# A change to a kernel

A Trainium2 kernel in Tile for eight cores. Each change is traced through the code before it is run; then its result is given, and at the end why.

## The inputs

From the reference program:

~~~python
kernel_name = 'mk_recurrent_d1_jaxref_r8_e8dd9a'
~~~

The reference program's inputs, by name, type and shape, before any split over the cores:

~~~text
L0_attn_x: bfloat16 [2, 2048, 128]
L0_attn_time_decay: bfloat16 [16, 1]
L0_attn_time_first: bfloat16 [16, 1]
L0_attn_time_mix: bfloat16 [1, 1, 128]
L0_attn_Wk: bfloat16 [128, 128]
L0_attn_Wv: bfloat16 [128, 128]
L0_attn_Wr: bfloat16 [128, 128]
L0_attn_Wo: bfloat16 [128, 128]
L0_ffn_Wg: bfloat16 [128, 8]
L0_ffn_bg: bfloat16 [8]
L0_ffn_W1: bfloat16 [8, 128, 512]
L0_ffn_b1: bfloat16 [8, 512]
L0_ffn_W2: bfloat16 [8, 512, 128]
L0_ffn_b2: bfloat16 [8, 128]
~~~

## The kernel

This version passes the check below.

~~~python
import functools
import concourse.bass as bass
from concourse import mybir
from concourse.libnrt import (
    PhysicalAddress,
    get_dma_mask_from_physical,
    logical_to_physical_core_id,
)
from concourse.masks import make_identity
BF = mybir.dt.bfloat16
F16 = mybir.dt.float16
F32 = mybir.dt.float32
U32 = mybir.dt.uint32
POOL = mybir.EngineType.Pool
SP = mybir.EngineType.SP
AF = mybir.ActivationFunctionType
OP = mybir.AluOpType
AX = mybir.AxisListType
NT = 512
CAP = 112
STEP = CAP + 1
def input_shard_spec():
    return {}
@functools.cache
def phys_of(parity):
    return [logical_to_physical_core_id(lg, parity, trn_type="TRN2") for lg in range(128)]
def route(arm, rank):
    base = arm.logical - arm.logical % 8
    dst = phys_of(arm.node_id_4 & 1)[base + rank]
    pa = PhysicalAddress.from_phys(dst)
    return pa.pnc, pa.rid, get_dma_mask_from_physical(arm.pa.phys, dst)
def arriving(arm, senders):
    base = arm.logical - arm.logical % 8
    phys = phys_of(arm.node_id_4 & 1)
    return sum(
        bin(get_dma_mask_from_physical(phys[base + r], arm.pa.phys)).count("1")
        for r in senders
    )
def kernel(tc, ins, outs):
    ctx = [
        tc.sbuf_pool(name="sb", bufs=1),
        tc.sbuf_pool(name="wk", bufs=2),
        tc.psum_pool(name="ps", bufs=1),
        tc.manual_schedule(),
    ]
    sb, wk, ps, _ = (c.__enter__() for c in ctx)
    Kernel(tc, ins, outs[0], sb, wk, ps).run()
    for c in reversed(ctx):
        c.__exit__(None, None, None)
def flat(ap):
    return ap.rearrange("p a b -> p (a b)")
IOK = dict(allow_small_or_imprecise_dtypes=True)
B48 = [128, 4, 8]
class Kernel:
    def __init__(self, tc, ins, out, sb, wk, ps):
        self.tc, self.ins, self.out, self.sb, self.wk, self.ps = tc, ins, out, sb, wk, ps
        self.nc = tc.nc
    def T(self, name, shape, dt=BF):
        return self.sb.tile(shape, dt, name=name)
    def bank(self, name, tag, shape, dt=F32):
        return self.ps.tile(shape, dt, name=name, tag=tag, bufs={"tr": 2, "sm": 1, "big": 5}[tag])
    def run(self):
        tc, nc, ins, T = self.tc, self.nc, self.ins, self.T
        V, A, G = nc.vector, nc.scalar, nc.gpsimd
        x = ins["L0_attn_x"]
        td, tf, tmix = (ins["L0_attn_time_" + n] for n in ("decay", "first", "mix"))
        Wg, bg, W1, b1, W2, b2 = (ins["L0_ffn_" + n] for n in ("Wg", "bg", "W1", "b1", "W2", "b2"))
        self.every = T("every", [128, 7, 4, 128])
        self.mine = T("mine", [128, 4, 128])
        self.carry = T("carry", [128, 2, 3], F32)
        self.edge = T("edge", [128, 2, 3], F32)
        self.zero1 = T("zero1", [128, 1], F32)
        self.xt = T("xt", [128, 5, 128])
        self.wg = T("wg", [128, 8])
        self.bgb = T("bgb", [128, 8])
        self.small = T("small", [128, 3])
        self.wall = T("wall", [128, 4, 128])
        self.w1 = T("w1", [128, 8, 512])
        self.w2 = T("w2", [128, 8, 4, 128])
        self.b1b = T("b1b", [128, 128])
        self.b2r = T("b2r", [128, 4, 128])
        self.onesb = T("onesb", [128, 512])
        self.oh = T("oh", [128, 128])
        self.cst = T("cst", [128, 2], F32)
        self.dp3 = T("dp3", [128, 3], F32)
        self.sdum = T("sdum", [128, 1], F32)
        self.ident = T("ident", [128, 128])
        xt, wall, small, ident = self.xt, self.wall, self.small, self.ident
        G.memset(self.carry[:], 0.0)
        G.memset(self.zero1[:], 0.0)
        V.memset(self.onesb[:].bitcast(U32), 0x3F803F80)
        V.memset(xt[:, 4, :].bitcast(U32), 0)
        V.memset(self.cst[:, 0:1], 1e-5)
        V.memset(self.cst[:, 1:2], 60.0)
        V.memset(self.b1b[:].bitcast(U32), 0)
        V.memset(self.oh[:].bitcast(U32), 0)
        V.memset(flat(self.b2r[:]).bitcast(U32), 0)
        V.memset(self.dp3[:, 0:1], 1.0)
        A.activation(self.sdum[:], self.cst[:, 1:2], AF.Sqrt)
        A.dma_start(out=self.wg[:], in_=Wg[:, :])
        for arm in tc.SwitchCoreId([SP], n=256):
            me = arm.logical % 8
            b, c = me // 4, me % 4
            nc.sync.dma_start(
                out=xt[:, 0:4, :],
                in_=x[b, c * NT : (c + 1) * NT, :].rearrange("(p j) d -> p j d", p=128),
            )
            if c:
                nc.sync.dma_start(out=xt[0:1, 4, :], in_=x[b, c * NT - 1 : c * NT, :])
        wn = ["L0_attn_" + n for n in ("Wk", "Wv", "Wr", "Wo")]
        for i in range(3):
            nc.sync.dma_start(out=wall[:, i, :], in_=ins[wn[i]][:, :])
        A.dma_start(out=self.bgb[:], in_=bg[:].unsqueeze(0).broadcast_to([128, 8]))
        make_identity(nc, ident[:])
        self.rev = T("rev", B48, F32)
        G.iota(self.rev[:], [[0, 4], [-1, 8]], base=8, channel_multiplier=0, **IOK)
        G.dma_start(out=small[:, 2:3], in_=tmix[0, 0, :].unsqueeze(1))
        G.dma_start(out=small[:, 0:1], in_=td[:, :].unsqueeze(1).broadcast_to([16, 8, 1]))
        G.dma_start(out=small[:, 1:2], in_=tf[:, :].unsqueeze(1).broadcast_to([16, 8, 1]))
        nc.sync.dma_start(out=self.w1[:, 0:4], in_=W1[0:4].rearrange("e d h -> d e h"))
        nc.sync.dma_start(
            out=self.b1b[:, 0:32].rearrange("p (e c) -> p e c", c=4),
            in_=b1[:, :].rearrange("e (p c) -> p e c", p=128),
        )
        for h in (0, 4):
            nc.sync.dma_start(
                out=self.w2[:, h : h + 4], in_=W2[h : h + 4].rearrange("e (p c) d -> p e c d", p=128)
            )
            if h == 0:
                nc.sync.dma_start(out=self.w1[:, 4:8], in_=W1[4:8].rearrange("e d h -> d e h"))
        nc.sync.dma_start(out=wall[:, 3, :], in_=ins[wn[3]][:, :])
        for j in range(4):
            nc.sync.dma_start(out=self.b2r[8 * j : 8 * j + 8, j, :], in_=b2[:, :])
        with tc.collective(
            replica_groups=[list(range(8))], shared_outs=[self.every[:], self.carry[:]], sems=4
        ) as cc:
            self.cc = cc
            self.main()
        o = self.out.rearrange("b (c p j) d -> p (b c) j d", p=128, j=4)
        for arm in tc.SwitchCoreId([SP], n=256):
            if arm.logical % 8 == 0:
                for h in (0, 2):
                    hs = slice(h, h + 2)
                    nc.sync.dma_start(out=o[:, 0, hs], in_=self.mine[:, hs])
                    nc.sync.dma_start(out=o[:, 1:, hs], in_=self.every[:, :, hs])
    def dummy(self, n, cols=512):
        p = self.bank("dum", "big", [128, 512])
        for _ in range(n):
            self.nc.tensor.matmul(p[:, 0:cols], self.onesb[:, 0:128], self.onesb[:, 0:cols])
    def send_edge(self, i):
        cc = self.cc
        for arm in self.tc.SwitchCoreId([POOL], n=256):
            me = arm.logical % 8
            g, c = me // 4 * 4, me % 4
            for dist in range(1, 4):
                to = (c + dist) % 4
                pnc, rid, mask = route(arm, g + to)
                cc.remote_dma(
                    self.carry[:, i, dist - 1 : dist],
                    self.edge[:, i, dist - 1 : dist] if to > c else self.zero1[:],
                    remote_sem=cc.sems[i],
                    pid=pnc,
                    routing_id=rid,
                    dma_engine_mask=mask,
                )
            cc.wait_inc(
                cc.sems[i],
                arriving(arm, [g + (c + d) % 4 for d in range(1, 4)]),
                acquire=[self.carry[:, i, :]],
            )
    def main(self):
        tc, nc, T, bank, dummy, cc = self.tc, self.nc, self.T, self.bank, self.dummy, self.cc
        V, A, G, PE = nc.vector, nc.scalar, nc.gpsimd, nc.tensor
        xt, wg, bgb, small, wall, b1b, b2r, onesb = (
            getattr(self, n) for n in "xt wg bgb small wall b1b b2r onesb".split()
        )
        ident, cst, sdum, dp3, edge, carry = (getattr(self, n) for n in "ident cst sdum dp3 edge carry".split())
        oh = self.oh[:, 0:32].rearrange("p (a b) -> p a b", b=8)
        lt = T("lt", [128, 128])
        G.affine_select(
            lt[:],
            onesb[:, 0:128],
            pattern=[[1, 128]],
            compare_op=OP.is_gt,
            fill=0.0,
            base=0,
            channel_multiplier=-1,
        )
        smf = T("smf", [128, 6], F32)
        etf, tm, tm1, ndec, D1 = (smf[:, i : i + 1] for i in range(1, 6))
        self.iota = iota = T("iota", [128, 8, CAP], F16)
        rev = self.rev
        self.est = est = T("est", B48, F32)
        self.pcol = T("pcol", [128, 8], F32)
        tio = T("tio", [128, 4, 128], F32)
        self.iden16 = T("iden16", [128, 128], F16)
        self.ones16 = T("ones16", [128, 128], F16)
        S = T("S", [128, 2, 1 + NT])
        G.iota(est[:], [[0, 4], [STEP, 8]], base=0, channel_multiplier=0, **IOK)
        V.memset(self.ones16[:], 1.0)
        V.memset(S[:, :, 0:1], 0.0)
        dummy(4)
        xTp = bank("xTp", "tr", [128, 4, 128], BF)
        xT = T("xT", [128, 4, 128])
        for j in range(4):
            PE.transpose(xTp[:, j, :], xt[:, j, :], ident[:])
        csp = bank("csp", "sm", [128, 8])
        PE.matmul(csp[:], onesb[:, 0:128], wg[:])
        dummy(3)
        wA = T("wA", [128, 3, 128])
        wB = T("wB", [128, 3, 128])
        st = T("st", [128, 5, 6], F32)
        mv = T("mv", [128, 5, 2], F32)
        wgc = T("wgc", [128, 8], F32)
        ws = T("ws", [128, 3, 8])
        def stats(j):
            V.bn_stats(st[:, j, :], xt[:, j, :])
        def aggr(j):
            V.bn_aggr(mv[:, j, :], st[:, j, :])
        csn = T("csn", [128, 8], F32)
        zb = T("zb", [128, 32])
        V.memset(zb[:].bitcast(U32), 0)
        A.activation(csn[:], csp[:], AF.Copy, scale=-1.0 / 128)
        for h in (0, 2):
            A.copy(flat(xT[:, h : h + 2, :]), flat(xTp[:, h : h + 2, :]))
        G.tensor_tensor(wgc[:], csn[:], wg[:], OP.add)
        G.tensor_copy(ws[:, 0, :], wgc[:])
        G.iota(iota[:], [[STEP, 8], [1, CAP]], base=0, channel_multiplier=0, **IOK)
        G.tensor_copy(tm, small[:, 2:3])
        G.tensor_scalar(tm1, small[:, 2:3], -1.0, 1.0, OP.mult, OP.add)
        for j in range(5):
            stats(j)
        for j in range(5):
            aggr(j)
        V.tensor_tensor(wgc[:], wgc[:], ws[:, 0, :], OP.subtract)
        V.tensor_copy(ws[:, 1, :], wgc[:])
        V.tensor_tensor(ws[:, 2, :], wgc[:], ws[:, 1, :], OP.subtract)
        std = T("std", [128, 5], F32)
        rstd = T("rstd", [128, 5], F32)
        A.activation(std[:], mv[:, :, 1], AF.Sqrt, bias=cst[:, 0:1])
        nmr = T("nmr", [128, 2], F32)
        G.tensor_scalar(nmr[:], mv[:, 3:5, 0], -1.0, 0.0, OP.mult, OP.add)
        t0 = T("t0", B48, F32)
        t1 = T("t1", B48, F32)
        V.reciprocal(rstd[:], std[:])
        V.tensor_tensor(
            t0[:], bgb[:].unsqueeze(1).broadcast_to(B48), std[:, 0:4].unsqueeze(2).broadcast_to(B48), OP.mult
        )
        A.activation(sdum[:], cst[:, 0:1], AF.Exp)
        self.xn = xn = T("xn", [128, 5, 128])
        def norm(j):
            V.tensor_scalar(xn[:, j, :], xt[:, j, :], mv[:, j, 0:1], rstd[:, j : j + 1], OP.subtract, OP.mult)
        G.tensor_tensor(nmr[:], nmr[:], rstd[:, 3:5], OP.mult)
        for j in (3, 4):
            G.tensor_scalar(xn[:, j, :], xt[:, j, :], rstd[:, j : j + 1], nmr[:, j - 3 : j - 2], OP.mult, OP.add)
        gp = bank("gp", "sm", B48)
        PE.matmul(flat(gp[:]), onesb[:, 0:128], zb[:], start=True, stop=False)
        for i in range(3):
            for j in range(4):
                PE.matmul(gp[:, j, :], xT[:, j, :], ws[:, i, :], start=False, stop=i == 2 and j == 3)
        wT = bank("wT", "tr", [128, 512], BF)
        for i in range(3):
            PE.transpose(wT[:, i * 128 : (i + 1) * 128], wall[:, i, :], ident[:])
        dummy(2)
        A.activation(flat(wA[:, 0:2, :]), wT[:, 0:256], AF.Copy, scale=tm)
        A.activation(flat(wB[:, 0:2, :]), wT[:, 0:256], AF.Copy, scale=tm1)
        mx = T("mx", [128, 4], F32)
        norm(0)
        V.tensor_tensor(t1[:], gp[:], t0[:], OP.add)
        norm(1)
        V.tensor_reduce(mx[:], t1[:], AX.X, OP.max)
        V.tensor_tensor(t1[:], t1[:], mx[:].unsqueeze(2).broadcast_to(B48), OP.is_equal)
        norm(2)
        V.tensor_tensor(t1[:], t1[:], rev[:], OP.mult)
        V.tensor_reduce(mx[:], t1[:], AX.X, OP.max)
        V.tensor_tensor(oh, t1[:], mx[:].unsqueeze(2).broadcast_to(B48), OP.is_equal)
        G.tensor_copy(self.iden16[:], ident[:])
        G.iota(self.pcol[:], [[STEP, 8]], base=0, channel_multiplier=1, **IOK)
        G.iota(tio[:], [[1, 4], [4, 128]], base=0, channel_multiplier=0, **IOK)
        xnTp = bank("xnTp", "tr", [128, 5, 128], BF)
        for j in range(5):
            PE.transpose(xnTp[:, j, :], xn[:, j, :], ident[:])
            if j < 4:
                dummy(2, 128)
        xnT = T("xnT", [128, 1 + NT])
        A.copy(xnT[:, 1:].rearrange("d (p j) -> d j p", j=4), xnTp[:, 0:4, :])
        A.copy(xnT[:, 0:1], xnTp[:, 4, 0:1])
        A.activation(smf[:, 0:2], small[:, 0:2], AF.Exp)
        A.activation(D1, smf[:, 0:1], AF.Exp, scale=-1.0)
        A.activation(dp3[:, 1:2], smf[:, 0:1], AF.Exp, scale=-512.0)
        A.activation(dp3[:, 2:3], smf[:, 0:1], AF.Exp, scale=-1024.0)
        G.tensor_scalar(ndec, smf[:, 0:1], -1.0, 0.0, OP.mult, OP.add)
        rk = bank("rk", "sm", [128, 5, 8])
        PE.matmul(flat(rk[:, 0:4, :]), lt[:], flat(oh), start=True, stop=False)
        for j in range(3):
            PE.matmul(
                rk[:, j + 1 : 4, :],
                onesb[:, 0:128],
                oh[:, j : j + 1, :].broadcast_to([128, 3 - j, 8]),
                start=False,
                stop=j == 2,
            )
        for j in range(4):
            PE.matmul(rk[:, 4, :], onesb[:, 0:128], oh[:, j, :], start=j == 0, stop=j == 3)
        slot = T("slot", [128, 4], F32)
        V.scalar_tensor_tensor(t1[:], rk[:, 0:4, :], float(CAP), est[:], OP.min, OP.add)
        V.tensor_tensor(t1[:], t1[:], oh, OP.mult)
        V.tensor_reduce(slot[:], t1[:], AX.X, OP.add)
        P = T("P", [128, 4, 8 * CAP])
        diag = T("diag", [128, 4, 128], F16)
        for j in range(4):
            self.onehot_slots(V, P, slot, j)
            self.diag_slot(diag, slot, j)
        most = T("most", [128, 1], mybir.dt.int32)
        V.tensor_reduce(most[:], rk[:, 4, :], AX.X, OP.max)
        dummy(3, 128)
        kvr = [None] * 3
        def project(i):
            p = bank("kvr%d" % i, "big", [128, NT])
            PE.matmul(p[:], wA[:, i, :], xnT[:, 1:], start=True, stop=False)
            PE.matmul(p[:], wB[:, i, :], xnT[:, 0:NT], start=False, stop=True)
            kvr[i] = p
        project(0)
        project(1)
        kt = T("kt", [128, NT], F32)
        self.bm = bm = T("bm", [128, 128])
        kk = T("kk", [128, 2, NT])
        er = T("er", [128, 4, 128], F32)
        dpow = T("dpow", [128, 4, 128], F32)
        b1T = bank("b1T", "big", [128, 128], BF)
        PE.transpose(b1T[:], b1b[:], ident[:])
        A.activation(kt[:], kvr[0][:], AF.Relu, bias=cst[:, 1:2], scale=-1.0)
        A.activation(kk[:, 1, :], kt[:], AF.Exp, bias=cst[:, 1:2], scale=-1.0)
        A.copy(bm[:], b1T[:])
        A.activation(wA[:, 2, :], wT[:, 256:384], AF.Copy, scale=tm)
        A.activation(wB[:, 2, :], wT[:, 256:384], AF.Copy, scale=tm1)
        xgp, srp = self.gather(P, diag)
        sr = T("sr", [128, 2, NT], F16)
        A.copy(sr[:, 0, :], srp[:])
        G.tensor_scalar(sr[:, 1, :], sr[:, 0, :], 1.0, float(-STEP), OP.mult, OP.add)
        xg = T("xg", [128, 8, CAP])
        hps = [None] * 8
        hT = [None] * 8
        for e in (0, 1):
            self.bias(hps, e)
        A.copy(flat(xg[:, 0:4, :]), xgp[0][:])
        A.copy(flat(xg[:, 4:8, :]), xgp[1][:])
        num = T("num", [128, 4, 128], F32)
        den = T("den", [128, 4, 128], F32)
        cer = T("cer", [128, 4, 128], F32)
        jm = lambda ap: ap.rearrange("p (t j) -> p j t", j=4)
        G.tensor_scalar(den[:], jm(kk[:, 1, :]), etf, 1e-16, OP.mult, OP.add)
        V.tensor_tensor(kk[:, 0, :], kk[:, 1, :], kvr[1][:], OP.mult)
        G.tensor_scalar(num[:], jm(kk[:, 0, :]), etf, 0.0, OP.mult, OP.add)
        for i in (1, 0):
            V.tensor_tensor_scan(S[:, i, 1:], D1.broadcast_to([128, NT]), kk[:, i, :], 0.0, OP.mult, OP.add)
            V.tensor_tensor(edge[:, i, :], dp3[:], S[:, i, NT : NT + 1].broadcast_to([128, 3]), OP.mult)
        self.send_edge(1)
        G.tensor_tensor(den[:], den[:], jm(S[:, 1, 0:NT]), OP.add)
        self.send_edge(0)
        G.tensor_tensor(num[:], num[:], jm(S[:, 0, 0:NT]), OP.add)
        Y = T("Y", [128, 8, 128])
        PT = T("PT", [128, 8, NT])
        yps = [None] * 4
        sin = T("sin", [128, 2], F32)
        woT = T("woT", [128, 128])
        rec = T("rec", [128, 4, 128], F32)
        rw = T("rw", [128, 4, 128])
        wT1, wT2 = (lambda e: self.l1(hps, hT, xg, e)), (lambda e: self.l2(hT, yps, Y, e))
        wT1(0)
        project(2)
        A.activation(er[:], jm(kvr[2][:]), AF.Tanh, scale=0.5)
        G.tensor_scalar(er[:], er[:], 1.0, 1.0, OP.mult, OP.add)
        wT1(1)
        self.bias(hps, 2)
        A.activation(dpow[:], tio[:], AF.Exp, scale=ndec)
        wT1(2)
        self.bias(hps, 3)
        for e in range(0, 8, 2):
            self.scatter_rows(V, PT, sr, e)
        ohTp = bank("ohTp", "sm", [128, 128], BF)
        PE.transpose(ohTp[:], self.oh[:], ident[:])
        ohT = T("ohT", [128, 128])
        for e in range(8):
            wT2(e)
            if e + 3 < 8:
                wT1(e + 3)
            if e + 4 < 8:
                self.bias(hps, e + 4)
            if e == 4:
                A.copy(ohT[:], ohTp[:])
        for i in (1, 0):
            V.tensor_reduce(sin[:, i : i + 1], carry[:, i, :], AX.X, OP.add)
            if i:
                V.scalar_tensor_tensor(den[:], dpow[:], sin[:, 1:2], den[:], OP.mult, OP.add)
        for h in (0, 2):
            hs = slice(h, h + 2)
            G.tensor_scalar(cer[:, hs], dpow[:, hs], sin[:, 0:1], 0.0, OP.mult, OP.add)
            G.tensor_tensor(num[:, hs], num[:, hs], cer[:, hs], OP.add)
            G.tensor_tensor(num[:, hs], num[:, hs], er[:, hs], OP.mult)
        V.reciprocal(rec[:, 0:2], den[:, 0:2])
        V.tensor_tensor(rw[:, 0:2, :], rec[:, 0:2, :], num[:, 0:2, :], OP.mult)
        V.reciprocal(rec[:, 2:4], den[:, 2:4])
        woTp = bank("woTp", "sm", [128, 128], BF)
        PE.transpose(woTp[:], wall[:, 3, :], ident[:])
        A.mul(woT[:], woTp[:], 0.5)
        yo = [bank("yo%d" % h, "big", [128, 2, 128]) for h in range(2)]
        for h in range(2):
            PE.matmul(flat(yo[h][:]), ohT[:], flat(b2r[:, 2 * h : 2 * h + 2, :]), start=True, stop=False)
        w = T("w", [128, 4, 128])
        sl = T("sl", [128, 4, 128], F32)
        A.activation(sdum[:], cst[:, 0:1], AF.Silu)
        for h in (0, 2):
            hs = slice(h, h + 2)
            if h:
                V.tensor_tensor(rw[:, hs, :], rec[:, hs, :], num[:, hs, :], OP.mult)
            self.scatter(yo, PT, Y, h // 2, True)
            sp = bank("sp%d" % h, "big", [128, 2, 128])
            for j in range(2):
                PE.matmul(sp[:, j, :], rw[:, h + j, :], woT[:])
            A.activation(sl[:, hs, :], yo[h // 2][:], AF.Silu)
            V.tensor_tensor(w[:, hs, :], sl[:, hs, :], sp[:], OP.mult)
            V.tensor_tensor(self.mine[:, hs, :], w[:, hs, :], xt[:, hs, :], OP.add)
            for arm in tc.SwitchCoreId([POOL], n=256):
                me = arm.logical % 8
                sem = cc.sems[2 + h // 2]
                if me == 0:
                    cc.wait_inc(sem, arriving(arm, range(1, 8)), acquire=[self.every[:, :, hs, :]])
                else:
                    pnc, rid, mask = route(arm, 0)
                    cc.remote_dma(
                        self.every[:, me - 1, hs, :],
                        self.mine[:, hs, :],
                        remote_sem=sem,
                        pid=pnc,
                        routing_id=rid,
                        dma_engine_mask=mask,
                    )
    def onehot_slots(self, eng, P, slot, j):
        eng.tensor_scalar(P[:, j, :], flat(self.iota[:]), slot[:, j : j + 1], None, OP.is_equal)
    def diag_slot(self, diag, slot, j):
        self.nc.gpsimd.tensor_scalar(diag[:, j, :], self.iden16[:], slot[:, j : j + 1], 0.0, OP.mult, OP.add)
    def gather(self, P, diag):
        xgp = [self.bank("xgp%d" % h, "big", [128, 4 * CAP]) for h in range(2)]
        for j in range(4):
            if j == 3:
                srp = self.slot_row(diag)
            for h in range(2):
                self.nc.tensor.matmul(
                    xgp[h][:],
                    self.xn[:, j, :],
                    P[:, j, 4 * CAP * h : 4 * CAP * (h + 1)],
                    start=j == 0,
                    stop=j == 3,
                )
        return xgp, srp
    def slot_row(self, diag):
        srp = self.bank("srp", "tr", [128, NT])
        for j in range(4):
            self.nc.tensor.matmul(srp[:, j * 128 : (j + 1) * 128], self.ones16[:], diag[:, j, :])
        return srp
    def scatter_rows(self, eng, PT, sr, e):
        eng.tensor_scalar(
            flat(PT[0:CAP, e : e + 2, :]), flat(sr[0:CAP]), self.pcol[0:CAP, e : e + 1], None, OP.is_equal
        )
    def bias(self, hps, e):
        hps[e] = self.bank("hp", "big", [128, 4, CAP])
        self.nc.tensor.matmul(
            hps[e][:],
            self.bm[:],
            self.ident[:, 4 * e : 4 * e + 4].unsqueeze(2).broadcast_to([128, 4, CAP]),
            start=True,
            stop=False,
        )
    def l1(self, hps, hT, xg, e):
        hp = hps[e]
        for c in range(4):
            self.nc.tensor.matmul(hp[:, c, :], self.w1[:, e, c::4], xg[:, e, :], start=False, stop=c == 3)
        hT[e] = self.wk.tile([128, 4, CAP], BF, name="hT", bufs=4)
        self.nc.scalar.activation(hT[e][:], hp[:], AF.Relu)
    def l2(self, hT, yps, Y, e):
        if e % 2 == 0:
            yps[e // 2] = self.bank("yp", "tr", [128, 2, 128])
        yp = yps[e // 2]
        for c in range(4):
            self.nc.tensor.matmul(yp[0:CAP, e % 2, :], hT[e][:, c, :], self.w2[:, e, c, :], start=c == 0, stop=c == 3)
        if e % 2:
            self.nc.scalar.copy(flat(Y[0:CAP, e - 1 : e + 1, :]), flat(yp[0:CAP]))
    def scatter(self, yo, PT, Y, h, last):
        for j in range(2):
            t = (2 * h + j) * 128
            for e in range(8):
                self.nc.tensor.matmul(
                    yo[h][:, j, :],
                    PT[0:CAP, e, t : t + 128],
                    Y[0:CAP, e, :],
                    start=False,
                    stop=last and e == 7 and j == 1,
                )
~~~

## The check

Each version is built for the chip and then run in the instruction-level simulator with its race detector on. The run must end, and the outputs must be finite and agree with the reference within bounds. A version can fail by a data race, a semaphore race, a deadlock, NaN or inf, wrong values, a read of memory that it has not written, or a refusal by the build. The simulator fills memory that was never written with NaN and refuses most reads of bytes that still belong to an earlier tile. Tile gives a tile its slot at its first write; tiles of one tag take their slots in the order in which the code first writes them, while other ready work may be reordered; a deadlock over slots is found when the kernel is built. The race detector takes semaphore waits and drains, with what follows from them, as order. Queue order serves between TensorE's matmuls and transposes, except in the row-tile case below; on another engine it does not order a compute instruction's write after an earlier compute instruction's read, whatever the distance. It also counts as data races, when nothing orders them, two engines on one PSUM bank and 32-partition quadrant, reads included; two matmuls from different row tiles of one tiling mode into one bank and quadrant; and two Pool instructions in which different Q7 cores both read or both write the same 16 partitions, the cores being counted from each operand's start partition. A wait on an engine's compute instruction covers its earlier compute instructions. Most reads of SBUF or PSUM bytes last written under another tensor's name are refused, padding included.

## Change 1, to the kernel above

~~~diff
--- before.py
+++ after.py
@@ -17,7 +17,7 @@
 OP = mybir.AluOpType
 AX = mybir.AxisListType
 NT = 512
-CAP = 112
+CAP = 104
 STEP = CAP + 1
 def input_shard_spec():
     return {}
@@ -226,8 +226,6 @@
         G.tensor_tensor(wgc[:], csn[:], wg[:], OP.add)
         G.tensor_copy(ws[:, 0, :], wgc[:])
         G.iota(iota[:], [[STEP, 8], [1, CAP]], base=0, channel_multiplier=0, **IOK)
-        G.tensor_copy(tm, small[:, 2:3])
-        G.tensor_scalar(tm1, small[:, 2:3], -1.0, 1.0, OP.mult, OP.add)
         for j in range(5):
             stats(j)
         for j in range(5):
@@ -253,6 +251,9 @@
         G.tensor_tensor(nmr[:], nmr[:], rstd[:, 3:5], OP.mult)
         for j in (3, 4):
             G.tensor_scalar(xn[:, j, :], xt[:, j, :], rstd[:, j : j + 1], nmr[:, j - 3 : j - 2], OP.mult, OP.add)
+            if j == 3:
+                G.tensor_copy(tm, small[:, 2:3])
+                G.tensor_scalar(tm1, small[:, 2:3], -1.0, 1.0, OP.mult, OP.add)
         gp = bank("gp", "sm", B48)
         PE.matmul(flat(gp[:]), onesb[:, 0:128], zb[:], start=True, stop=False)
         for i in range(3):
@@ -304,6 +305,8 @@
             PE.matmul(rk[:, 4, :], onesb[:, 0:128], oh[:, j, :], start=j == 0, stop=j == 3)
         slot = T("slot", [128, 4], F32)
         V.scalar_tensor_tensor(t1[:], rk[:, 0:4, :], float(CAP), est[:], OP.min, OP.add)
+        most = T("most", [128, 1], mybir.dt.int32)
+        V.tensor_reduce(most[:], rk[:, 4, :], AX.X, OP.max)
         V.tensor_tensor(t1[:], t1[:], oh, OP.mult)
         V.tensor_reduce(slot[:], t1[:], AX.X, OP.add)
         P = T("P", [128, 4, 8 * CAP])
@@ -311,8 +314,6 @@
         for j in range(4):
             self.onehot_slots(V, P, slot, j)
             self.diag_slot(diag, slot, j)
-        most = T("most", [128, 1], mybir.dt.int32)
-        V.tensor_reduce(most[:], rk[:, 4, :], AX.X, OP.max)
         dummy(3, 128)
         kvr = [None] * 3
         def project(i):
@@ -326,43 +327,49 @@
         self.bm = bm = T("bm", [128, 128])
         kk = T("kk", [128, 2, NT])
         er = T("er", [128, 4, 128], F32)
-        dpow = T("dpow", [128, 4, 128], F32)
+        dpow = T("dpow", [128, 4, 128])
         b1T = bank("b1T", "big", [128, 128], BF)
         PE.transpose(b1T[:], b1b[:], ident[:])
+        A.activation(wA[:, 2, :], wT[:, 256:384], AF.Copy, scale=tm)
         A.activation(kt[:], kvr[0][:], AF.Relu, bias=cst[:, 1:2], scale=-1.0)
         A.activation(kk[:, 1, :], kt[:], AF.Exp, bias=cst[:, 1:2], scale=-1.0)
         A.copy(bm[:], b1T[:])
-        A.activation(wA[:, 2, :], wT[:, 256:384], AF.Copy, scale=tm)
         A.activation(wB[:, 2, :], wT[:, 256:384], AF.Copy, scale=tm1)
-        xgp, srp = self.gather(P, diag)
-        sr = T("sr", [128, 2, NT], F16)
-        A.copy(sr[:, 0, :], srp[:])
-        G.tensor_scalar(sr[:, 1, :], sr[:, 0, :], 1.0, float(-STEP), OP.mult, OP.add)
+        xgp = self.gather(P)
         xg = T("xg", [128, 8, CAP])
         hps = [None] * 8
         hT = [None] * 8
-        for e in (0, 1):
-            self.bias(hps, e)
+        self.bias(hps, 0)
+        srp = self.slot_row(diag)
+        self.bias(hps, 1)
+        sr = T("sr", [128, 2, NT], F16)
         A.copy(flat(xg[:, 0:4, :]), xgp[0][:])
         A.copy(flat(xg[:, 4:8, :]), xgp[1][:])
+        A.copy(sr[:, 0, :], srp[:])
         num = T("num", [128, 4, 128], F32)
-        den = T("den", [128, 4, 128], F32)
+        ke = T("ke", [128, 4, 128])
         cer = T("cer", [128, 4, 128], F32)
         jm = lambda ap: ap.rearrange("p (t j) -> p j t", j=4)
-        G.tensor_scalar(den[:], jm(kk[:, 1, :]), etf, 1e-16, OP.mult, OP.add)
+        def scan(i):
+            V.tensor_tensor_scan(S[:, i, 1:], D1.broadcast_to([128, NT]), kk[:, i, :], 0.0, OP.mult, OP.add)
+        def edges(i):
+            V.tensor_tensor(edge[:, i, :], dp3[:], S[:, i, NT : NT + 1].broadcast_to([128, 3]), OP.mult)
+        G.tensor_scalar(ke[:], jm(kk[:, 1, :]), etf, 1e-16, OP.mult, OP.add)
+        scan(1)
         V.tensor_tensor(kk[:, 0, :], kk[:, 1, :], kvr[1][:], OP.mult)
+        edges(1)
+        scan(0)
+        edges(0)
+        self.send_edge(1)
+        G.tensor_scalar(sr[:, 1, :], sr[:, 0, :], 1.0, float(-STEP), OP.mult, OP.add)
         G.tensor_scalar(num[:], jm(kk[:, 0, :]), etf, 0.0, OP.mult, OP.add)
-        for i in (1, 0):
-            V.tensor_tensor_scan(S[:, i, 1:], D1.broadcast_to([128, NT]), kk[:, i, :], 0.0, OP.mult, OP.add)
-            V.tensor_tensor(edge[:, i, :], dp3[:], S[:, i, NT : NT + 1].broadcast_to([128, 3]), OP.mult)
-        self.send_edge(1)
-        G.tensor_tensor(den[:], den[:], jm(S[:, 1, 0:NT]), OP.add)
         self.send_edge(0)
         G.tensor_tensor(num[:], num[:], jm(S[:, 0, 0:NT]), OP.add)
         Y = T("Y", [128, 8, 128])
         PT = T("PT", [128, 8, NT])
         yps = [None] * 4
         sin = T("sin", [128, 2], F32)
+        dsin = T("dsin", [128, 128])
         woT = T("woT", [128, 128])
         rec = T("rec", [128, 4, 128], F32)
         rw = T("rw", [128, 4, 128])
@@ -376,23 +383,29 @@
         A.activation(dpow[:], tio[:], AF.Exp, scale=ndec)
         wT1(2)
         self.bias(hps, 3)
-        for e in range(0, 8, 2):
+        for e in range(0, 6, 2):
             self.scatter_rows(V, PT, sr, e)
         ohTp = bank("ohTp", "sm", [128, 128], BF)
         PE.transpose(ohTp[:], self.oh[:], ident[:])
         ohT = T("ohT", [128, 128])
+        den = bank("den", "big", [128, 4, 128])
         for e in range(8):
             wT2(e)
+            if e == 1:
+                PE.matmul(den[:], ident[:], ke[:], start=True, stop=False)
+                PE.matmul(den[:], ident[:], jm(S[:, 1, 0:NT]), start=False, stop=False)
             if e + 3 < 8:
                 wT1(e + 3)
             if e + 4 < 8:
                 self.bias(hps, e + 4)
             if e == 4:
                 A.copy(ohT[:], ohTp[:])
-        for i in (1, 0):
-            V.tensor_reduce(sin[:, i : i + 1], carry[:, i, :], AX.X, OP.add)
-            if i:
-                V.scalar_tensor_tensor(den[:], dpow[:], sin[:, 1:2], den[:], OP.mult, OP.add)
+            if e == 3:
+                PE.matmul(den[:], dsin[:], dpow[:], start=False, stop=True)
+        V.tensor_reduce(sin[:, 1:2], carry[:, 1, :], AX.X, OP.add)
+        V.tensor_scalar(dsin[:], ident[:], sin[:, 1:2], None, OP.mult)
+        V.tensor_reduce(sin[:, 0:1], carry[:, 0, :], AX.X, OP.add)
+        self.scatter_rows(V, PT, sr, 6)
         for h in (0, 2):
             hs = slice(h, h + 2)
             G.tensor_scalar(cer[:, hs], dpow[:, hs], sin[:, 0:1], 0.0, OP.mult, OP.add)
@@ -401,20 +414,22 @@
         V.reciprocal(rec[:, 0:2], den[:, 0:2])
         V.tensor_tensor(rw[:, 0:2, :], rec[:, 0:2, :], num[:, 0:2, :], OP.mult)
         V.reciprocal(rec[:, 2:4], den[:, 2:4])
+        V.tensor_tensor(rw[:, 2:4, :], rec[:, 2:4, :], num[:, 2:4, :], OP.mult)
         woTp = bank("woTp", "sm", [128, 128], BF)
         PE.transpose(woTp[:], wall[:, 3, :], ident[:])
         A.mul(woT[:], woTp[:], 0.5)
         yo = [bank("yo%d" % h, "big", [128, 2, 128]) for h in range(2)]
         for h in range(2):
             PE.matmul(flat(yo[h][:]), ohT[:], flat(b2r[:, 2 * h : 2 * h + 2, :]), start=True, stop=False)
+        for h in range(2):
+            self.scatter(yo, PT, Y, h, range(6))
+        for h in range(2):
+            self.scatter(yo, PT, Y, h, range(6, 8), True)
         w = T("w", [128, 4, 128])
         sl = T("sl", [128, 4, 128], F32)
         A.activation(sdum[:], cst[:, 0:1], AF.Silu)
         for h in (0, 2):
             hs = slice(h, h + 2)
-            if h:
-                V.tensor_tensor(rw[:, hs, :], rec[:, hs, :], num[:, hs, :], OP.mult)
-            self.scatter(yo, PT, Y, h // 2, True)
             sp = bank("sp%d" % h, "big", [128, 2, 128])
             for j in range(2):
                 PE.matmul(sp[:, j, :], rw[:, h + j, :], woT[:])
@@ -440,11 +455,9 @@
         eng.tensor_scalar(P[:, j, :], flat(self.iota[:]), slot[:, j : j + 1], None, OP.is_equal)
     def diag_slot(self, diag, slot, j):
         self.nc.gpsimd.tensor_scalar(diag[:, j, :], self.iden16[:], slot[:, j : j + 1], 0.0, OP.mult, OP.add)
-    def gather(self, P, diag):
+    def gather(self, P):
         xgp = [self.bank("xgp%d" % h, "big", [128, 4 * CAP]) for h in range(2)]
         for j in range(4):
-            if j == 3:
-                srp = self.slot_row(diag)
             for h in range(2):
                 self.nc.tensor.matmul(
                     xgp[h][:],
@@ -453,7 +466,7 @@
                     start=j == 0,
                     stop=j == 3,
                 )
-        return xgp, srp
+        return xgp
     def slot_row(self, diag):
         srp = self.bank("srp", "tr", [128, NT])
         for j in range(4):
@@ -486,10 +499,10 @@
             self.nc.tensor.matmul(yp[0:CAP, e % 2, :], hT[e][:, c, :], self.w2[:, e, c, :], start=c == 0, stop=c == 3)
         if e % 2:
             self.nc.scalar.copy(flat(Y[0:CAP, e - 1 : e + 1, :]), flat(yp[0:CAP]))
-    def scatter(self, yo, PT, Y, h, last):
+    def scatter(self, yo, PT, Y, h, experts, last=False):
         for j in range(2):
             t = (2 * h + j) * 128
-            for e in range(8):
+            for e in experts:
                 self.nc.tensor.matmul(
                     yo[h][:, j, :],
                     PT[0:CAP, e, t : t + 128],
~~~

### Trace

1. The hunks, in order.
- `CAP` 112 to 104, `STEP` 113 to 105; `iota`, `est`, `pcol`, `P`, `xg`, `hT`, `hp`, `xgp` and the `[0:CAP]` slices follow.
- The writes of `tm`, `tm1` move into the `j == 3` trip of the `xn` loop.
- `most` is reduced from `rk` before `slot` is finished.
- `dpow` becomes bf16, and the copy into `wA[:, 2, :]` moves earlier.
- `gather` loses `diag`; `slot_row` runs between `bias(hps, 0)` and `bias(hps, 1)`; `sr` is written later.
- SBUF `den` gives way to `ke` (bf16 SBUF) and a PSUM `den` (tag "big"). `scan` and `edges` interleave, and `dsin` is new.
- `scatter_rows` for 6 moves behind the carry reductions. Three `den` matmuls join the expert loop; `sin` and `dsin` are written after that loop.
- The second `rw` write moves up, and `scatter` takes an expert range with both halves issued before the `sp` loop.

2. `CAP` = 104. Slots for expert e run from 105e to 105e + 103, so the last is 735 + 103 = 838. This is an exact integer in fp16. A rank of 104 or more becomes 105e + 104, which no `iota` entry names, so such a token is dropped. 512 tokens over 8 experts average 64. Does any expert exceed 104 tokens? The drawn data are not printed, so this stays open. Shapes: `xgp` has 4·104 = 416 fp32 = 1664 bytes, one bank; `hp` is the same size. `P` reads `4*CAP*h`, i.e. 0:416 and 416:832, which match its 832 columns. The shapes hold.

3. `tm`, `tm1`. Are they written before `A.activation(flat(wA[:, 0:2, :]), ..., scale=tm)`? The loop `for j in (3, 4)` writes them after `xn[:, 3]`, and the activation stands further down. `small[:, 2:3]` comes from a Pool DMA in `run`. Writer precedes reader, so Tile records the dependency; closed.

4. `most` reads `rk[:, 4, :]` on Vector after the matmuls that fill it, in the same bank as the other Vector read. Writer and reader are ordered by the tile dependency. It releases `rk` sooner, which is harmless to the next "sm" tile, `ohTp`.

5. Gather and `sr`. `srp` takes a "tr" slot of two. `wT` is last read by `A.activation(wB[:, 2, :], ...)`, and `xnTp` by the copies into `xnT`; both readers stand earlier. `sr[:, 0]` is written by `A.copy(sr[:, 0, :], srp[:])`, then `sr[:, 1]` by Pool, then `scatter_rows` reads both. `hp` for e = 0 and 1 plus `xgp[0]`, `xgp[1]` and `kvr[1]` make five "big" banks. `kvr[1]` is freed by the `kk[:, 0]` multiply, which waits on no later PE instruction, so `project(2)` gets its slot. No cycle.

6. Scans and edges. `scan(1)` reads `kk[:, 1]`, written by the Scalar Exp. `kk[:, 0]` is written before `scan(0)`. `edges(1)` reads `S[:, 1, 512:513]` after `scan(1)`, and `edges(0)` follows `scan(0)`. `send_edge(1)` and `send_edge(0)` follow both edge writes, so each remote transfer has its source. `ke` is written on Pool from SBUF only, a legal operand set. Semaphore indices 0 and 1 and the wait counts are unaltered. Closed.

7. `den` in PSUM, legality and bits. `PE.matmul(den[:], ident[:], ke[:], start=True, stop=False)` has a bf16 [128,128] stationary and 512 moving columns; the output is 4·128 fp32 = 2048 bytes, one bank. The Trainium skill (PSUM) states that one matmul output fits in one bank and that the first matmul of a group clears the bits, later ones adding. The bank is `den`'s own, so no other group's start clears it while it is open. Pool no longer touches `den`, as PSUM requires; Vector reads it through `reciprocal` with one PSUM input. The arithmetic is ke + S + diag(sin)·dpow, which is what the scalar form computed.

8. Slots with `den` live. It is first written at e = 1, after `wT2(1)`; `hp` 4 was started at e = 0. At e = 1 `wT1(4)` and `bias` for 5 follow, then 6 and 7. Could `den` starve these? Each `hp` is freed by its own Relu, and at most four are live beside `den`. `yo[0]`, `yo[1]` and `sp` come afterwards, when the `hp` tiles drain. A slot sum alone produces no cycle.

9. The third `den` matmul. Who writes `dsin` before it? The code order is:
`if e == 3:` / `PE.matmul(den[:], dsin[:], dpow[:], start=False, stop=True)`, inside `for e in range(8)`;
then, dedented past the loop, `V.tensor_reduce(sin[:, 1:2], carry[:, 1, :], ...)` and `V.tensor_scalar(dsin[:], ident[:], sin[:, 1:2], None, OP.mult)`.
By hand: e = 0 runs `wT2(0)`, `wT1(3)`, `bias` 4; e = 1 adds the two `den` matmuls; e = 2 adds none; e = 3 runs `wT2(3)`, `wT1(6)`, `bias` 7, then the matmul with stationary `dsin`. Trips 4 to 7 follow. Only after trip 7 is the single write of `dsin` traced.

10. Is there another writer? `dsin = T("dsin", [128, 128])` only declares the tile; no memset in `run` names it, and no other line does. Tile derives dependencies from the accesses already traced, so at e = 3 there is no earlier write to wait for. The later Vector write becomes a write after that read, ordered behind the matmul instead of before it. The multiplication would therefore always use bytes never written under this name, on every schedule. Nor does the slot exist then, since a tile gets one at its first write. The stationary is all 128 partitions by 128 columns, so every `den` element is touched.

11. Remaining places. `dpow` bf16 is written by the Exp before the loop and read by the e = 3 matmul and by Pool's `cer`; both are legal. `scatter_rows(V, PT, sr, 6)` writes `PT` 6 and 7 before the scatter over `range(6, 8)`. `scatter(..., range(6))` passes `last` False; the second call stops at e == 7, j == 1 in each half. The `rw` writes follow `rec` and `num`. `woTp` and `ohTp` share the "sm" slot, `ohTp` being copied at e = 4, earlier. These close.

12. Weighing. The read of `dsin` before its only write is certain, does not depend on timing, and is met in the expert loop before any output exists. The dropped-token question of step 2 is only possible and would appear later, as wrong values. A build-time stop over the missing slot is the nearest alternative form, but the printed lines show the fault as a read of unwritten memory. The forecast is that the check stops on the `dsin` operand of the third `den` matmul.

Verdict before the run: it reads memory that it has not written, or goes out of bounds (chance of passing: 4 in 100).

### Result

The version read memory that it had not written, or went out of bounds.

~~~text
concourse.bass_interp.WorkerFailure: Worker process crashed during simulation: 1 (exit code 1), 2 (exit code 1), 3 (exit code 1), 4 (exit code 1), 5 (exit code 1), 6 (exit code 1), 7 (exit code 1), 8 (exit code 1)
Worker 1 raised RuntimeError: Attempt to read data for sbuf tensor dsin_2884 (id: 70) accessed memory that's uninitialized
(The other workers' errors are in this exception's `raised`, and on stderr.)
~~~

## Trying a fix

Steps 9 and 10 found it: the message's `dsin_2884` is `dsin`, read by the third `den` matmul at `e == 3`; workers 1 to 8 all crash. A repair has to trace `sin[:, 1:2]` and `dsin` earlier; ahead of the expert loop, Vector's own order stays unchanged.

~~~diff
--- before.py
+++ after.py
@@ -389,4 +389,6 @@
         PE.transpose(ohTp[:], self.oh[:], ident[:])
         ohT = T("ohT", [128, 128])
+        V.tensor_reduce(sin[:, 1:2], carry[:, 1, :], AX.X, OP.add)
+        V.tensor_scalar(dsin[:], ident[:], sin[:, 1:2], None, OP.mult)
         den = bank("den", "big", [128, 4, 128])
         for e in range(8):
@@ -403,6 +405,4 @@
             if e == 3:
                 PE.matmul(den[:], dsin[:], dpow[:], start=False, stop=True)
-        V.tensor_reduce(sin[:, 1:2], carry[:, 1, :], AX.X, OP.add)
-        V.tensor_scalar(dsin[:], ident[:], sin[:, 1:2], None, OP.mult)
         V.tensor_reduce(sin[:, 0:1], carry[:, 0, :], AX.X, OP.add)
         self.scatter_rows(V, PT, sr, 6)
~~~

The matmul at `e == 3` now finds an earlier write of `dsin` and waits for it. That write waits for the peers' carries, whose sends need only `edge` and no later TensorE work, so no cycle arises. The "big" tag still peaks at five with `den`, `yo0`, `yo1`, `sp0` and `sp2`. What the fault may have hidden is an expert above 104 tokens, or bf16 rounding of `ke`, `dsin` and `dpow`; both seem less likely than a pass. Chance of passing: 86 in 100.

The patched version passed the check.

The run confirms that tracing both Vector lines ahead of the loop cures the fault; it was not run on a chip. The two hunks are one move and nothing of the change is given up. By the code order, placing the third `den` matmul behind the old `dsin` write would also remove the early read, at the cost of its place among the experts; that form was not run. The forecast's "need only `edge`" is false: sends with `to` not above `c` read `zero1`. Its five "big" tiles are also never all in use together: the first write of `sp2` reads `rw[:, 2, :]`, which is computed after the last read of `den`.

## Why change 1 failed

Tile takes dependencies from accesses in code order, so a write traced after a read is ordered behind it; the check's text lists a read of memory that the version has not written among the ways to fail, and the message shows that this read of `dsin` was refused. Before the change, `sin[:, 1:2]` was reduced just ahead of the `den` update that used it.

A chip would be harmed too (not run): by the code, `den` would gain a product with whatever those SBUF bytes held, and `rec` is computed from `den`.

The trace in hindsight. The forecast was right. Steps 9 and 10 decided it.

Step 5 leaves out `kvr[0]` and `b1T`, which are "big" tiles too. The Relu into `kt` and `A.copy(bm[:], b1T[:])` free both, so the step's count of five live tiles stands. Step 8 rests on "A slot sum alone produces no cycle" and gives its "at most four" without a derivation; the patched version keeps those tiles and was built, so the build doubt closes there.

Step 12's alternative, a build stop over a missing slot, did not occur. Step 2's doubt about experts with more than 104 tokens does not decide the check on its inputs, since the patched version keeps `CAP = 104` and its outputs stay within the bounds.

To carry over. For each read that a change adds or moves, find the write of those bytes in code order and confirm that it stands before the read; in an unrolled loop it must stand before the read in the trip that makes it.
